# A change to a kernel

A Trainium2 kernel in Tile. Each change is traced through the code before it is run; then its result is given, and at the end why.

## The inputs

From the reference program:

~~~python
kernel_name = 'mk_gnn_ffn_d1_gnn_r16_d39c63'
~~~

The reference program's inputs, by name, type and shape:

~~~text
x: float32 [6250, 256]
src: int32 [100000]
dst: int32 [100000]
L0_gnn_W: float32 [256, 256]
L0_gnn_att_src: float32 [8, 32]
L0_gnn_att_dst: float32 [8, 32]
L0_gnn_bias: float32 [256]
L0_gnn_W_res: float32 [256, 256]
L0_gnn_ln1_g: float32 [256]
L0_gnn_ln1_b: float32 [256]
L0_gnn_ln2_g: float32 [256]
L0_gnn_ln2_b: float32 [256]
L0_gnn_ffn_w1: float32 [256, 1024]
L0_gnn_ffn_b1: float32 [1024]
L0_gnn_ffn_w2: float32 [1024, 256]
L0_gnn_ffn_b2: float32 [256]
L0_ffn_Wr: float32 [256, 8]
L0_ffn_br: float32 [8]
L0_ffn_ln_g: float32 [8, 256]
L0_ffn_ln_b: float32 [8, 256]
L0_ffn_W1: float32 [8, 256, 1024]
L0_ffn_b1: float32 [8, 1024]
L0_ffn_W2: float32 [8, 1024, 256]
L0_ffn_b2: float32 [8, 256]
~~~

## The kernel

This version passes the check below. Parts that the changes do not touch are left out, as marked.

~~~python
from contextlib import ExitStack, nullcontext
import concourse.bass as bass
import concourse.tile as tile
from concourse import mybir
from concourse._compat import with_exitstack
from concourse.masks import make_identity
F32 = mybir.dt.float32
BF16 = mybir.dt.bfloat16
I32 = mybir.dt.int32
U32 = mybir.dt.uint32
AF = mybir.ActivationFunctionType
ALU = mybir.AluOpType
# ... lines 13 to 15 left out
P = 128
# ... lines 17 to 20 left out
G = 4
W32 = 32
BIG = float(1 << 20)
ROOM = {"PE": 7.5, "DVE": 7.6, "ACT": 5.0, "POOL": 2.6, "SP": 1e9}
EDGES = {"PE": 1.3, "DVE": 2.0}
BEHIND = {"PE": 0.5, "DVE": 1.4}
ROOM_AFTER = {"PE": 3.9, "DVE": 3.5, "ACT": 3.5, "POOL": 2.6, "SP": 1e9}
QUEUE = 40.0
def other_path(tc, env):
    nc = tc.nc
    (NT, NP, H, HD, D, DA, DT, ET, NE) = (env[k] for k in
                                          ("NT", "NP", "H", "HD", "D", "DA", "DT", "ET", "NE"))
# ... lines 33 to 36 left out
        env[k] for k in ("acc_lo", "acc_hi", "KHI", "abp", "srct", "dstt", "ident", "pcol", "jrow",
                         "zeros"))
    with ExitStack() as octx:
        op = octx.enter_context(tc.tile_pool(name="op", bufs=1))
        ops = octx.enter_context(tc.tile_pool(name="ops", bufs=1, space=PSUM))
        before = op.tile([P, P], F32, name="before")
# ... lines 43 to 64 left out
            same = op.tile([P, P], F32, name="same")
# ... lines 66 to 116 left out
        nc.sync.dma_start(accd[NP:, :], zeros[:, :DA])
        with tc.For_i(0, NT) as t:
            hb = op.tile([P, DT], F32, name="hb")
            nc.sync.dma_start(hb, tab_s[bass.ds(t * P, P), :])
            ab = op.tile([P, DA], F32, name="ab")
# ... lines 122 to 126 left out
        with tc.For_i(0, ET) as i:
# ... lines 128 to 130 left out
            ge = op.tile([P, 2 * H], F32, name="ge")
            gather(gh, tab_s, ci[:, 0:1])
            gather(ga, tab_a, ci[:, 0:1])
            gather(ge, tab_e, ci[:, 1:2])
            nc.vector.tensor_add(ga, ga, ge[:, :H])
            nc.vector.scalar_tensor_tensor(ga, ga, SLOPE, ga, op0=ALU.mult, op1=ALU.max)
            nc.vector.tensor_sub(ga, ga, ge[:, H:])
            msg = op.tile([P, DA], F32, name="omsg")
# ... lines 139 to 142 left out
            po = ops.tile([P, DA], F32, name="po")
            nc.tensor.matmul(po, same, msg, start=True, stop=True)
            so = op.tile([P, DA], F32, name="so")
# ... lines 146 to 153 left out
def gnn_moe_kernel(
    ctx: ExitStack,
# ... lines 156 to 181 left out
):
    nc = tc.nc
    N, D = x.shape
    H, HD = att_src.shape
    NE = src.shape[0]
    F = ffn_w1.shape[1]
    E = Wr.shape[1]
    KD = D // P
    KF = F // P
    NT = -(-N // P)
    NP = NT * P
    LAST = N - (NT - 1) * P
    DA = D + H
# ... lines 195 to 199 left out
    while EP < ET:
# ... lines 201 to 207 left out
        groups.append((EP, m))
        EP += G * m
    NQ = len(groups)
    NW = NQ * G
    runs = []
    for q, (t0, m) in enumerate(groups):
        if not runs or runs[-1][1] != m:
            runs.append([q, m, t0, 0, 0])
# ... lines 216 to 221 left out
    BT = 256
    BJ = BT // P
    NB = (2 * N + E * (BT - 1)) // BT
    NS = min(NB, -(-(2 * N + E * BT // 2) // BT))
    NF = min(NS, -(-2 * N // BT) + 1)
    AHEAD = 3
    NX = NB + NS - NF + AHEAD
    turn_of = list(range(NF - (NS - NF)))
    for i in range(NS - NF):
        turn_of += [NF - (NS - NF) + i, NF + i]
    turn_of += range(NS, NX)
# ... lines 233 to 239 left out
    GHI = min([q for q in range(NQ) if groups[q][0] * P >= edge], default=NQ)
# ... lines 241 to 248 left out
    cp = ctx.enter_context(tc.tile_pool(name="const", bufs=1))
    dp = ctx.enter_context(tc.tile_pool(name="dram", bufs=1, space=DRAM))
    rp = ctx.enter_context(tc.tile_pool(name="route", bufs=1))
    gnn = ctx.enter_context(ExitStack())
    gp = gnn.enter_context(tc.tile_pool(name="gnn", bufs=1))
# ... lines 254 to 264 left out
    accd = dp.tile([NP + P, DA], F32, name="accd")
    acc_lo = gp.tile([P, KHI + 2, DA], F32, name="acc_lo")
    hi_pool = ctx.enter_context(ExitStack())
    acc_hi = hi_pool.enter_context(tc.tile_pool(name="hi", bufs=1, side="right")).tile(
        [P, NT + 1 - KHI, DA], F32, name="acc_hi")
# ... lines 270 to 275 left out
    gdp = gnn.enter_context(tc.tile_pool(name="gdp", bufs=2))
    before = gnn.enter_context(ExitStack())
    op_ = before.enter_context(tc.tile_pool(name="before", bufs=1, side="right"))
# ... lines 279 to 286 left out
    PR_B1, PR_G, PR_B = 0, E * KF, E * KF + E * KD
    PR_FB1 = PR_B + E * KD
    PR_L1G, PR_L1B = PR_FB1 + KF, PR_FB1 + KF + KD
# ... lines 290 to 311 left out
    after = cp.tile([P, P], F32, name="after")
# ... lines 313 to 327 left out
    pe = cp.tile([P, E, KF + 2 * KD], F32, name="pe")
# ... lines 329 to 333 left out
    def first_group(t):
        share = min(1.0, (t * P / N) ** 0.5)
        e = NE * share - 5.0 * (NE * share * (1.0 - share)) ** 0.5
        return max([q for q in range(NQ) if groups[q][0] * P <= e], default=0)
# ... lines 338 to 393 left out
    with ExitStack() as actx:
        ap_ = actx.enter_context(tc.tile_pool(name="a1", bufs=1, side="right"))
        aw = actx.enter_context(tc.tile_pool(name="aw", bufs=3, side="right"))
        aps = actx.enter_context(tc.tile_pool(name="aps", bufs=2, space=PSUM))
        ap1 = actx.enter_context(tc.tile_pool(name="ap1", bufs=1, space=PSUM))
# ... lines 399 to 446 left out
        for r0, w, c0 in ((PR_B1, KF, 0), (PR_G, KD, KF), (PR_B, KD, KF + KD)):
# ... lines 448 to 483 left out
        for i0, (t0, t1) in enumerate(sets):
# ... lines 485 to 498 left out
            xt = aw.tile([P, G, KD, P], F32, name="xt", bufs=2)
            for j in range(n):
# ... lines 501 to 511 left out
                for k in range(KD):
                    nc.scalar.activation(xt[:, j, k, :], tp[:, k, :], AF.Identity,
# ... lines 514 to 516 left out
                for k in range(KD):
                    nc.tensor.matmul(ph, xt[:, j, k, :], wc[:, k, :], start=k == 0,
# ... lines 519 to 530 left out
            nc.sync.dma_start(xt_d[t0:t1].rearrange("t p c -> p t c"),
                              xt[:, :n].rearrange("p t k c -> p t (k c)"))
# ... lines 533 to 560 left out
        red = ap_.tile([P, 1], F32, name="red")
        nc.vector.tensor_sub(tmp[:, :, 1:], drf[:, :, 1:], drf[:, :, :P - 1])
        nc.vector.memset(tmp[:, :, 0:1], 0.0)
        nc.vector.tensor_reduce(red, tmp.rearrange("p c e -> p (c e)"), axis=AX.X, op=ALU.min)
        nc.vector.tensor_scalar(bad[:, 2:3], red, 0.0, None, op0=ALU.is_lt)
# ... lines 566 to 607 left out
        first = wb[:, :NW].rearrange("p (q j) -> p q j", j=G)
        gi = ap_.tile([P, NQ], I32, name="gi")
        kff = ap_.tile([P, NQ], F32, name="kff")
        nc.vector.tensor_copy(gi, first[:, :, 0])
# ... lines 612 to 621 left out
        nc.vector.tensor_scalar(kff, kff, float(P), None, op0=ALU.mult)
        sn = ap_.tile([P, NQ], F32, name="sn")
        for j in range(G):
            q = slice(j * W32, (j + 1) * W32)
            nc.vector.tensor_scalar(sn[q], first[q, :, j], pcol[q], float(-j * W32), op0=ALU.add,
# ... lines 627 to 630 left out
        nc.vector.tensor_sub(sn, first[:, :, 0], kff)
# ... lines 632 to 639 left out
        nc.vector.scalar_tensor_tensor(limit, first[:, :, 0], P - 0.5, limit, op0=ALU.add,
                                       op1=ALU.min)
        wl = ap_.tile([P, NW], F32, name="wl")
        nc.vector.scalar_tensor_tensor(
            wl.rearrange("p (q j) -> p q j", j=G), first, W32 - 0.5,
# ... lines 645 to 654 left out
        nc.vector.tensor_reduce(red, real, axis=AX.X, op=ALU.max)
        nc.vector.tensor_scalar(bad[:, 3:4], red, 0.0, None, op0=ALU.is_gt)
        nc.vector.tensor_sub(real[:, 1:], endt[:, 0, 1:], endt[:, 1, :EP - 1])
        nc.vector.memset(real[:, 0:1], 0.0)
        nc.vector.tensor_reduce(red, real, axis=AX.X, op=ALU.min)
        nc.vector.tensor_scalar(bad[:, 4:5], red, 0.0, None, op0=ALU.is_lt)
        badr = ap_.tile([P, 1], F32, name="badr")
        nc.vector.tensor_reduce(badr, bad, axis=AX.X, op=ALU.max)
        pc = ap1.tile([P, 1], F32, name="pb")
        nc.tensor.matmul(pc, ones, badr, start=True, stop=True)
        good = ap_.tile([P, 1], F32, name="good")
        nc.vector.tensor_scalar(good, pc, 0.5, None, op0=ALU.is_lt)
        nc.vector.tensor_scalar(other, pc, 0.5, None, op0=ALU.is_gt)
        stmp = lrf.rearrange("p c e -> p (c e)")[:, :EP]
        nc.vector.tensor_scalar(stmp, srct, float(DUMMY), good, op0=ALU.subtract, op1=ALU.mult)
        nc.vector.tensor_scalar(srce, stmp, float(DUMMY), None, op0=ALU.add)
        for c in range(NCW - 1, max(CHI, NCW - 2) - 1, -1):
            fetch_nodes(c, ap_, 2)
        split_rows(ap_)
    with tc.If(nc.values_load(other[0:1, 0:1], min_val=0, max_val=1) > 0):
        other_path(tc, locals())
    before.close()
    gw = gnn.enter_context(tc.tile_pool(name="gw", bufs=1))
    w1_sb = gw.tile([P, KD, F], F32, name="w1_sb")
    w2_sb = gw.tile([P, KF, D], F32, name="w2_sb")
# ... lines 680 to 688 stand in the diff
    edges = gnn.enter_context(ExitStack())
    bg = edges.enter_context(tc.tile_pool(name="bg", bufs=4))
    bw = edges.enter_context(tc.tile_pool(name="bw", bufs=2))
    bps = edges.enter_context(tc.tile_pool(name="bps", bufs=1, space=PSUM))
    right = ctx.enter_context(ExitStack())
    live = {}
    def step_tiles(s, a):
        q, i = order[s]
        t0, m = groups[q]
        return a[:, t0:t0 + G * m].rearrange("p (j m) -> p j m", m=m)[:, :, i]
    def fetch(s):
        gs = bg.tile([P, G, DT], F32, name="gs")
        q, i = order[s]
        t0, m = groups[q]
        for j in range(G):
            t = t0 + j * m + i
            nc.gpsimd.indirect_dma_start(
                out=gs[:, j, :], out_offset=None, in_=tab_s,
                in_offset=bass.IndirectOffsetOnAxis(ap=srce[:, t:t + 1], axis=0))
        live[s, "gs"] = gs
    def spread(s):
        q, i = order[s]
        oh = bw.tile([P, G, W32], F32, name="oh", bufs=6)
# ... lines 712 to 715 left out
        if i == 0:
            qd = bw.tile([P, G, 2 * H], F32, name="qd", bufs=3)
# ... lines 718 to 721 left out
    def turn_spread(s):
        po = cps.tile([P, KD, 2 * P], F32, name="pt", bufs=2)
        nc.tensor.transpose(po[:, 0, :P], live[s, "oh"].rearrange("p j r -> p (j r)"), ident)
        oht = bw.tile([P, P], F32, name="oht")
        nc.scalar.activation(oht, po[:, 0, :P], AF.Copy)
        live[s, "oht"] = oht
    def give(s):
# ... lines 729 to 731 left out
        fac = bw.tile([P, G * 2 * H], F32, name="fac")
        nc.scalar.activation(fac, pz, AF.Copy)
        live[s, "pz"] = fac
    def weigh(s):
        gs = live.pop((s, "gs"))
        ww = bw.tile([P, G, 2 * H], F32, name="ww")
        nc.vector.tensor_tensor(ww, gs[:, :, D:],
                                live.pop((s, "pz")).rearrange("p (j c) -> p j c", j=G), op=ALU.mult)
        msg = bw.tile([P, G, DA], F32, name="msg")
# ... lines 741 to 746 left out
    def add_tiles(s):
        q, i = order[s]
        last = i == groups[q][1] - 1
        oh, msg = live.pop((s, "oh")), live.pop((s, "msg"))
        if i == 0:
            live[q, "pl"] = bps.tile([P, DA], F32, name="pl")
        pl = live[q, "pl"]
        for j in range(G):
            nc.tensor.matmul(pl[j * W32:(j + 1) * W32, :], oh[:, j, :], msg[:, j, :],
                             start=i == 0, stop=last)
        if last:
            part = bw.tile([P, DA], F32, name="part")
            nc.scalar.activation(part, pl, AF.Copy)
            live[q, "part"] = part
    def behind_group(f):
        def g(s):
            q, i = order[s]
            if i == groups[q][1] - 1:
                f(q)
        return g
    @behind_group
    def place(q):
        oh2 = bw.tile([P, P], F32, name="oh2")
        nc.vector.tensor_scalar(oh2, jrow[:, :P], snloc[:, q:q + 1], None, op0=ALU.is_equal)
        live[q, "oh2"] = oh2
    @behind_group
    def add_nodes(q):
# ... lines 774 to 780 stand in the diff
    @behind_group
    def sum_up(q):
        half = acc_hi if q >= GHI else acc_lo
        k = nc.vector.value_load(kfi[0:1, q:q + 1], min_val=0, max_val=half.shape[1] - 2)
        to = half[:, bass.ds(k, 2), :]
        nc.vector.tensor_add(to, to, live.pop((q, "p2")))
    STAGES = ((sum_up, 6), (weigh, 3), (give, 2), (add_tiles, 4), (place, 4), (turn_spread, 1),
              (spread, 0), (add_nodes, 5), (fetch, 0))
    LASTST = 6
    class Task:
        def __init__(self, fn, eng, cost, deps=(), take=None, free=None):
            self.fn, self.eng, self.cost, self.take, self.free = fn, eng, cost, take, free
            self.deps = []
            for d in deps:
                d, gap = d if isinstance(d, tuple) else (d, None)
                if gap is None:
                    gap = 0 if d.eng == eng == "DVE" else 1
                self.deps.append((d, gap))
            self.step = None
    pending, urgent = [], []
    held = []
    def task(*a, **k):
        t = Task(*a, **k)
        if urgent:
            pending.insert(urgent[0], t)
            urgent[0] += 1
        else:
            pending.append(t)
        return t
    def run_tasks(s, room):
        more = True
        while more:
            more = False
            for t in list(pending):
                if ((t.take and held.count(t.take) == 2) or room[t.eng] <= 0.0
                        or any(d.step is None or d.step + gap > s for d, gap in t.deps)):
                    continue
                pending.remove(t)
                t.step = s
                room[t.eng] -= t.cost
                if t.take:
                    held.append(t.take)
                if t.free:
                    held.remove(t.free)
                t.fn()
                more = True
    def back(tasks, n):
        return tasks[-n:][:1] if len(tasks) >= n else []
    def turn(src, to, env, scale=None):
        n = env["n"]
        pt = cps.tile([P, KD, 2 * P], F32, name="pt", bufs=2)
        for j in range(n):
            for k in range(KD):
                nc.tensor.transpose(pt[:, k, j * P:(j + 1) * P], src[:, j, k * P:(k + 1) * P],
                                    ident)
        xt = cw.tile([P, KD, 2 * P], F32, name=f"turned_{to}")
        if scale is None:
            nc.scalar.activation(xt[:, :, :n * P], pt[:, :, :n * P], AF.Copy)
        else:
            for k in range(KD):
                nc.scalar.activation(xt[:, k, :n * P], pt[:, k, :n * P], AF.Identity,
                                     bias=scale[:, KD + k:KD + k + 1], scale=scale[:, k:k + 1])
        env[to] = xt
    def up(c, env, w1, func, b):
        W = env["n"] * P
        if c % 2 == 0:
            env["ph"] = cps.tile([P, 2, 2 * P], F32, name="ph", bufs=2)
        ph = env["ph"]
        for k in range(KD):
# ... lines 850 to 856 stand in the diff
        if j == 0 and c0 == 0:
            env["py"] = cps.tile([P, 2, D], F32, name="py", bufs=2)
        if c0 == 0 and "row" in env:
            nc.tensor.matmul(env["py"][:, j, :], one3, env["row"], start=True, stop=False)
# ... lines 861 to 874 stand in the diff
            for c in range(0, KF, 2):
                dn.append(task(lambda j=j, c=c: down(j, c, c + 2, env, w2()), "PE", 0.92,
                               [(dn[-1], 0)] if dn else [ups[-1], *more2],
                               take=None if dn else "py"))
        if not urgent:
            before = [t for t in waiting if t.step is None]
            for t in before:
                pending.remove(t)
            every = KF // len(before) if before else 1
            for i, t in enumerate(before):
                pending.insert(pending.index(ups[min((i + 1) * every, KF) - 1]) + 1, t)
            waiting[:] = dn
# ... lines 887 to 892 stand in the diff
    topi = rp.tile([P, NT, 8], U32, name="topi")
    slots = [rp.tile([P, NT], I32, name=f"slot{k}") for k in range(2)]
    xes = {}
    def load_nodes(t0, n, env):
        xin = cw.tile([P, 2, D], F32, name="xin", bufs=3)
        res = cw.tile([P, 2, D], F32, name="res")
        full = min(t0 + n, NT - 1) if LAST < P else t0 + n
        if full < t0 + n:
            nc.vector.memset(xin[:, n - 1, :], 0.0)
        if full > t0:
            nc.sync.dma_start(xin[:, :full - t0, :],
                              x[t0 * P:full * P, :].rearrange("(t p) d -> p t d", p=P))
        if full < t0 + n:
            nc.sync.dma_start(xin[:LAST, n - 1, :], x[(NT - 1) * P:N, :])
        nc.sync.dma_start(res[:, :n],
                          res_d[t0 * P:(t0 + n) * P, :].rearrange("(t p) d -> p t d", p=P))
        env["xin"], env["res"] = xin, res
    def divide(t0, n, env):
        a = acc_lo[:, t0:t0 + n, :] if t0 <= KHI else acc_hi[:, t0 - KHI:t0 - KHI + n, :]
        if t0 == KHI:
            nc.vector.tensor_tensor(a, a, acc_hi[:, 0:n, :], op=ALU.add)
        rd = cw.tile([P, 2, H], F32, name="rd")
        nc.vector.reciprocal(rd[:, :n], a[:, :, D:])
        av_ = a[:, :, :D].rearrange("p t (h d) -> p t h d", h=H)
        nc.vector.tensor_tensor(av_, av_, rd[:, :n, :, None].to_broadcast([P, n, H, HD]),
                                op=ALU.mult)
        res = env["res"]
        nc.vector.tensor_add(res[:, :n], res[:, :n], a[:, :, :D])
    def norm_out(n, env):
        o = env["res"]
        mv = cw.tile([P, 2, 2], F32, name="mvc")
        r = cw.tile([P, 2], F32, name="rc")
        for j in range(n):
            bn(cw, mv[:, j, :], o[:, j, :])
        rstd(cw, r[:, :n], mv[:, :n, 1], EPS)
        nm = cw.tile([P, 2], F32, name="nm")
        nc.vector.scalar_tensor_tensor(nm[:, :n], mv[:, :n, 0], -1.0, r[:, :n], op0=ALU.mult,
                                       op1=ALU.mult)
        env["nm"], env["r"] = nm, r
    def norm_rows(n, env):
        for j in range(n):
            oj = env["res"][:, j, :]
# ... lines 935 to 942 stand in the diff
        xn = env["xin"]
        nc.vector.tensor_add(xn[:, :n], xn[:, :n], env["py"][:, :n])
    def norm_new(t0, n, env):
        for j in range(n):
            bn(cw, mv3[:, t0 + j, :], env["xin"][:, j, :])
        v = mv3[:, t0:t0 + n, 1]
        rr = cw.tile([P, 2], F32, name="rr", bufs=4)
        nb = cw.tile([P, 2], F32, name="nb", bufs=4)
        vv = cw.tile([P, 4], F32, name="vv", bufs=4)
        rs = cw.tile([P, 4], F32, name="rs", bufs=4)
        for i, e in enumerate((EPS2, EPS)):
            nc.vector.tensor_scalar(vv[:, i * n:(i + 1) * n], v, e, None, op0=ALU.add)
        rsqrt(cw, rs[:, :2 * n], vv[:, :2 * n])
        nc.vector.tensor_mul(rr[:, :n], rs[:, :n], rs[:, n:2 * n])
        nc.vector.tensor_mul(rr[:, :n], rr[:, :n], vv[:, :n])
        nc.vector.scalar_tensor_tensor(nb[:, :n], mv3[:, t0:t0 + n, 0], -1.0, rs[:, :n],
                                       op0=ALU.mult, op1=ALU.mult)
        env["rr"], env["nb"], env["rs"] = rr, nb, rs
    def store_new(t0, n, env):
        for j in range(n):
# ... lines 963 to 966 left out
    def place_of(u):
        return units[u + 1][1] if u % 2 == 0 and u + 1 < len(units) else 0
    def make_normed(n, env, u):
        if u % 2 == 0:
            xes[u // 2] = cw.tile([P, 4, DX], F32, name="xe")
        xe = xes[u // 2][:, place_of(u):place_of(u) + 2, :D]
        for j in range(n):
            nc.scalar.activation(xe[:, j, :], env["xin"][:, j, :], AF.Identity,
                                 bias=env["nb"][:, j:j + 1], scale=env["rs"][:, j:j + 1])
        env["xe"] = xe
    def logits(n, env):
        pl = cps.tile([P, 2, 2 * P], F32, name="ph", bufs=2)[:, 0, :]
        for j in range(n):
            for k in range(KD):
                nc.tensor.matmul(pl[:, j * E:(j + 1) * E], env["rt"][:, k, j * P:(j + 1) * P],
                                 wr_sb[:, k, :], start=k == 0, stop=k == KD - 1)
        lt = cw.tile([P, 2 * E], F32, name="lt")
        nc.scalar.activation(lt[:, :n * E], pl[:, :n * E], AF.Copy)
        env["pl"] = lt
    def choose(t0, n, env):
        for j in range(n):
            lg = cw.tile([P, E], F32, name="lg")
            nc.vector.scalar_tensor_tensor(lg, env["pl"][:, j * E:(j + 1) * E],
                                           env["rr"][:, j:j + 1], br_bc, op0=ALU.mult,
                                           op1=ALU.add)
# ... lines 992 to 998 stand in the diff
    def first_product(n, env):
        py = cps.tile([P, 2, D], F32, name="py", bufs=2)
        for j in range(n):
            nc.tensor.matmul(py[:, j, :], one3, brow[:, 0, :], start=True, stop=False)
            for k in range(KD):
                nc.tensor.matmul(py[:, j, :], env["xt"][:, j, k, :], wres[:, k, :], start=False,
# ... lines 1005 to 1011 stand in the diff
        nc.sync.dma_start(res_d[t0 * P:(t0 + n) * P, :].rearrange("(t p) d -> p t d", p=P),
                          env["rg"][:, :n])
# ... lines 1014 to 1020 stand in the diff
        ab = task(lambda: take_product(n, env), "ACT", 0.3 * n,
                  [pr, *[(d, 0) for d in back(firsts, 2)]], free="py")
        firsts.append(task(lambda: store_first(t0, n, env), "SP", 0.0, [ab]))
    stores, loads, turned, added, normed, chosen_, scattered = [], [], [], [], [], [], []
    def node_loads(u):
        t0, n, _ = units[u]
        env = {"n": n, "row": brow[:, 1, :]}
        loads.append(task(lambda: load_nodes(t0, n, env), "SP", 0.0,
                          [(firsts[u], 0), *[(d, 0) for d in back(turned, 2) + back(added, 2)
                                             + back(normed, 3) + back(stores, 3)]]))
        return env
    def node_unit(u, env):
        t0, n, _ = units[u]
# ... lines 1034 to 1043 stand in the diff
        stores.append(task(lambda: store_new(t0, n, env), "SP", 0.0, [(tk, 2)]))
        free = scattered[u - 4] + scattered[u - 3] if u >= 4 and u % 2 == 0 else []
        mn = task(lambda: make_normed(n, env, u), "ACT", 0.55 * n,
                  [nn, *[(d, 0) for d in free]])
        tn = task(lambda: turn(env["xe"], "rt", env), "PE", 0.3 * n,
                  [mn, *[(d, 0) for d in back(chosen_, 2)]])
        lo = task(lambda: logits(n, env), "PE", 0.9 * n, [tn])
        ch = task(lambda: choose(t0, n, env), "DVE", 0.65 * n, [lo])
        turned.append(turns[-1])
        normed.append(mn)
        added.append(ao)
        chosen_.append(ch)
        if t0 == KHI:
            last_hi.append(dv)
        return ch
    ecap = cp.tile([P, E], F32, name="ecap")
    nc.vector.tensor_scalar(ecap, jrow[:, :E], float(CAP), None, op0=ALU.mult)
    cnt = rp.tile([P, E], F32, name="cnt")
    nfull = rp.tile([P, E], F32, name="nfull")
    listed = rp.tile([P, 1], F32, name="listed")
    total = rp.tile([P, 1], I32, name="total")
# ... lines 1065 to 1073 left out
    def mark(t0, n, env):
# ... lines 1075 to 1077 left out
        for k in range(2):
# ... lines 1079 to 1081 left out
            oh.append(o)
# ... lines 1083 to 1096 left out
    def append(t0, n, env, c):
        xe, ex = xes[c], env["less"]
        w0 = cw.tile([P, 4], F32, name="w0")
        nc.vector.tensor_scalar(w0[:, :n], ex[:, :n], 1.0, None, op0=ALU.add)
        nc.vector.reciprocal(w0[:, :n], w0[:, :n])
        nc.vector.tensor_copy(xe.bitcast(I32)[:, :n, D], number[:, t0:t0 + n])
        nc.vector.tensor_copy(xe[:, :n, D + 1], topi[:, t0:t0 + n, 0])
        nc.vector.tensor_mul(xe[:, :n, D + 2], ex[:, :n], w0[:, :n])
        nc.vector.tensor_sub(xe[:, :n, D + 3], w0[:, :n], xe[:, :n, D + 2])
    def count(env):
        pr = cps.tile([P, 2, 2 * P], F32, name="ph", bufs=2)[:, 0, :]
        m = env["m"].rearrange("p e t -> p (e t)")
        nc.tensor.matmul(pr[:, :4 * E], after, m, start=True, stop=True)
        nc.tensor.matmul(pr[:, 4 * E:8 * E], ones, m, start=True, stop=True)
        rt = cw.tile([P, 2, 4 * E], F32, name="counts", bufs=1)
        nc.scalar.activation(rt.rearrange("p a e -> p (a e)"), pr[:, :8 * E], AF.Copy)
        env["pr"] = rt
    def rank(t0, n, env):
        pr = env["pr"]
        pos = cw.tile([P, E, 4], F32, name="pos")
        incl = cw.tile([P, E, 4], F32, name="incl")
        flat = [a.rearrange("p e t -> p (e t)") for a in (pos, incl)]
        nc.vector.tensor_tensor_scan(flat[1], seg4.rearrange("p e t -> p (e t)"), pr[:, 1], 0.0,
                                     op0=ALU.mult, op1=ALU.add)
        nc.vector.tensor_tensor(flat[0], pr[:, 0], flat[1], op=ALU.add)
        nc.vector.tensor_sub(flat[0], flat[0], pr[:, 1])
        off = cw.tile([P, E], F32, name="off")
        nc.vector.tensor_add(off, cnt, ecap)
        nc.vector.tensor_tensor(pos, pos, off[:, :, None].to_broadcast([P, E, 4]), op=ALU.add)
        for k in range(2):
            o = env["oh"][k]
            nc.vector.tensor_mul(o[:, :, :n], o[:, :, :n], pos[:, :, :n])
            sf = cw.tile([P, 4], F32, name="sf")
            nc.vector.tensor_reduce(sf[:, :n], o[:, :, :n].rearrange("p e t -> p t e"), axis=AX.X,
# ... lines 1131 to 1136 stand in the diff
        nf = cw.tile([P, 2, E], F32, name="nf", bufs=1)
        new = cw.tile([P, 2, E], F32, name="new", bufs=1)
        if final:
            for i, more in enumerate((BT // 2 - 1, BT - 1)):
                nc.vector.tensor_scalar(ci[:, i], cnt, float(more), None, op0=ALU.add)
        else:
            nc.vector.tensor_copy(ci[:, 0], cnt)
        nc.vector.tensor_scalar(ci[:, :m], ci[:, :m], BT.bit_length() - 1, None,
                                op0=ALU.arith_shift_right)
        nc.vector.tensor_copy(nf[:, :m], ci[:, :m])
        nc.vector.tensor_sub(new[:, 0], nf[:, 0], nfull)
        if final:
            nc.vector.tensor_sub(new[:, 1], nf[:, 1], nf[:, 0])
        flat = new.rearrange("p m e -> p (m e)")[:, :m * E]
        end = cw.tile([P, 2 * E], F32, name="end", bufs=1)[:, :m * E]
        nc.vector.tensor_tensor_scan(end, ones[:, :m * E], flat, 0.0, op0=ALU.mult, op1=ALU.add)
        nc.vector.tensor_scalar(end, end, listed, None, op0=ALU.add)
        start = cw.tile([P, 2 * E], F32, name="start", bufs=1)[:, :m * E]
        nc.vector.tensor_sub(start, end, flat)
        rb = cw.tile([P, 2 * E], F32, name="rb", bufs=1)[:, :m * E]
        nc.vector.tensor_sub(rb[:, :E], nfull, start[:, :E])
        if final:
            nc.vector.tensor_sub(rb[:, E:], nf[:, 0], start[:, E:])
        for i in range(m):
            r = rb[:, i * E:(i + 1) * E]
            nc.vector.scalar_tensor_tensor(r, r, float(BT), ecap, op0=ALU.mult, op1=ALU.add)
        pos = jrow[:, lo:hi]
        if final:
            assert lo <= NF
            pos = cw.tile([P, n], F32, name="posb", bufs=1)
            more = cw.tile([P, 1], F32, name="more")
            nc.vector.tensor_copy(pos, jrow[:, lo:hi])
            nc.vector.tensor_scalar(more, end[:, E - 1:E], NF + 0.5, float(-(NS - NF)),
                                    op0=ALU.is_gt, op1=ALU.mult)
            nc.vector.tensor_scalar(pos[:, NS - lo:], pos[:, NS - lo:], more, None, op0=ALU.add)
            nc.vector.scalar_tensor_tensor(
                pos[:, NF - lo:NS - lo], more[:, 0:1].to_broadcast([P, NS - NF]), BIG,
                pos[:, NF - lo:NS - lo], op0=ALU.mult, op1=ALU.add)
# ... lines 1175 to 1184 stand in the diff
        nc.vector.tensor_sub(is_, is_, ge)
# ... lines 1186 to 1192 stand in the diff
            i_ = is_[:, :, i * E:(i + 1) * E]
            nc.vector.tensor_tensor(i_, i_, jrow[:, None, :E].to_broadcast([P, n, E]), op=ALU.mult)
        nc.vector.tensor_reduce(red, is_, axis=AX.X, op=ALU.add)
        nc.vector.tensor_add(ebf[:, lo:hi], ebf[:, lo:hi], red)
        nc.vector.tensor_copy(rowi[:, lo:hi], rowf[:, lo:hi])
        nc.vector.tensor_copy(ebi[:, lo:hi], ebf[:, lo:hi])
        if not final:
            nc.vector.tensor_copy(nfull, nf[:, 0])
            nc.vector.tensor_scalar(listed, end[:, E - 1:E], float(begun), None, op0=ALU.max)
            nc.vector.tensor_add(start, cnt, ecap)
            nc.vector.tensor_copy(endi, start)
    placed, blanks = {u: [] for u in range(NT)}, []
    between = cp.tile([P, 1], F32, name="between")
    def scatter(u, j):
        t = units[u][0] + j
        n = rows(t)
        for k in range(2):
            st = nc.gpsimd.indirect_dma_start(
                out=xs, out_offset=bass.IndirectOffsetOnAxis(ap=slots[k][:n, t:t + 1], axis=0),
                in_=xes[u // 2][:n, place_of(u) + j, :], in_offset=None)
            tc.add_to_no_dep_group("slots", st.ins)
            placed[u].append(st.ins)
            for i in blanks:
                tc.add_manual_dep(st.ins, i.name, mybir.DependencyInfo(
                    mybir.DependencyClass.Sync, mybir.DependencyReason.DATA),
                    reason="the zeros come first")
            tc.declare_no_dep(st.ins, group="slots", reason="each token has slots of its own")
            nc.gpsimd.memset(between, 0.0)
    def clear(e):
# ... lines 1222 to 1226 left out
        blanks.append(st.ins)
    def chunk_tasks(us, final, before_final):
        t0, n = units[us[-1]][0], sum(units[u][1] for u in us)
        env = {}
        mk = task(lambda: mark(t0, n, env), "DVE", 0.9, [chosen_[u] for u in us])
        we = task(lambda: weight(t0, n, env), "ACT", 2.8, [mk])
        ad = task(lambda: append(t0, n, env, us[0] // 2), "DVE", 1.0, [we])
        co = task(lambda: count(env), "PE", 0.6, [mk])
        rk = task(lambda: rank(t0, n, env), "DVE", 2.6, [co])
# ... lines 1236 to 1241 left out
        assert final or hi <= NF + 1
        li = task(lambda: enlist(lo, hi, final, begun), "DVE", 3.6, [rk])
        sc = []
        for u in us:
            scattered.append([task(lambda u=u, j=j: scatter(u, j), "POOL", 2.6,
                                   [rk, ad, (stores[u], 0), *[(d, 0) for d in cleared]])
                              for j in range(units[u][1])])
            sc += scattered[-1]
        if before_final:
            cleared.extend([task(lambda e=e: clear(e), "SP", 0.0, [li]) for e in range(E)])
        if final:
            final_list.append(li)
        sure.append((begun, us[-1] + 1, [*sc, li]))
    def load_weights(b, env):
        e = nc.sync.value_load(ebi[0:1, b:b + 1], min_val=0, max_val=E - 1)
        w1b = moew[env["pool"]].tile([P, KD, F], F32, name="w1b")
        nc.sync.dma_start(w1b, W1[bass.ds(e, 1)].rearrange("e (k p) f -> p (e k) f", p=P))
        env["w1"] = w1b
    def load_seconds(b, env):
        e = nc.sync.value_load(ebi[0:1, b:b + 1], min_val=0, max_val=E - 1)
        ew = moew[env["pool"]]
        w2b = ew.tile([P, KF, D], F32, name="w2b")
        b2b = ew.tile([P, D], F32, name="b2b")
        nc.sync.dma_start(w2b, W2[bass.ds(e, 1)].rearrange("e (c p) d -> p (e c) d", p=P))
        nc.sync.dma_start(b2b, b2[bass.ds(e, 1), :].to_broadcast([P, D]))
        env["w"] = env["w1"], w2b, b2b
    def load_block(b, env):
# ... lines 1269 to 1273 left out
        if b < NS:
            for u, i in ((u, i) for u in placed for i in placed[u]):
                if u < env["units"]:
# ... lines 1277 to 1282 left out
    def load_params(b, env):
        e = nc.vector.value_load(ebi[0:1, b:b + 1], min_val=0, max_val=E - 1)
        pc = cw.tile([P, 1, KF + 2 * KD], F32, name="pc", bufs=3)
# ... lines 1286 to 1296 left out
    def finish(env):
        yb = cw.tile([P, 2, D], F32, name="yb", bufs=3)
        n = env["n"]
        nc.vector.tensor_tensor(yb[:, :n], env["py"][:, :n],
                                env["w"][2][:, None, :].to_broadcast([P, n, D]), op=ALU.add)
        env["yb"] = yb
    def weigh_block(env):
        for j in range(env["n"]):
            nc.scalar.activation(env["yb"][:, j, :], env["yb"][:, j, :], AF.Copy,
                                 scale=env["wt"][:, j:j + 1])
    def give_back(b, j, env):
        st = nc.gpsimd.indirect_dma_start(
            out=out, out_offset=bass.IndirectOffsetOnAxis(ap=tos[:, b, j:j + 1], axis=0),
            in_=env["yb"][:, j, :], in_offset=None, compute_op=ALU.add, bounds_check=N - 1,
            oob_is_err=False)
        tc.add_to_no_dep_group("given", st.ins)
        for i in env.setdefault("back", []):
            tc.declare_no_dep(st.ins, i, reason="a block holds a token once")
        env["back"].append(st.ins)
    def block_loads(i):
        b = turn_of[i]
# ... lines 1318 to 1327 stand in the diff
        env["lw2"] = task(lambda: load_seconds(b, env), "SP", 0.0,
                          [env["lw"], *[blocks[j] for j in user]])
        env["lx"] = task(lambda: load_block(b, env), "SP", 0.0, [*needs, *free])
        env["lp"] = task(lambda: load_params(b, env), "DVE", 0.4, [needs[-1], *free])
        ahead.append((b, env))
    def block_unit(b, env):
        n = env["n"]
        no = task(lambda: note(b, env), "DVE", 0.6,
                  [(env["lx"], 2), *[(d, 0) for d in back(stored, 4)]])
        dn = net(env, lambda: env["xb"], [(env["lx"], 2), env["lp"]], lambda: env["w1"],
                 lambda: env["w"][1], AF.Gelu, lambda: env["pc"][:, 0, :],
                 more=[(env["lw"], 2)], scale=lambda: env["pc"][:, 0, KF:],
                 more2=[(env["lw2"], 2)])
        firsts_up.append(ups_[-1])
        fi = task(lambda: finish(env), "DVE", 0.35 * n, [dn, *[(d, 0) for d in back(stored, 3)]],
                  free="py")
        wb_ = task(lambda: weigh_block(env), "ACT", 0.45 * n, [fi, no])
        for j in range(n):
            wb_ = task(lambda j=j: give_back(b, j, env), "POOL", 2.6, [wb_])
        stored.append(wb_)
        blocks.append(fi)
        notes.append(no)
    units = [(t, 2) for t in range(NT - 2, 0, -2)]
    if NT % 2:
        units.append((0, 1))
    units = [(t, n, order.index((first_group(t), groups[first_group(t)][1] - 1)))
             for t, n in units]
    assert all(first_group(t) >= GHI for t, n, f in units if t > KHI)
# ... lines 1356 to 1360 left out
    blocks, stored, cleared, sure, chunked, moew, last_hi, ahead = [], [], [], [], [0], [], [], []
    pools = []
    EARLY = 10
    final_list, there = [], None
    LATER = {6: (w1_sb, ffn_w1.rearrange("(k p) f -> p k f", p=P)),
             7: (l2g_bc, ln2_g[None, :].to_broadcast([P, D])),
             9: (w2_sb, ffn_w2.rearrange("(c p) d -> p c d", p=P))}
    s, u, since, was_nodes, loaded = 0, 0, [], False, {}
    with tc.manual_schedule():
        nc.sync.dma_start(xs[E * CAP:, :].rearrange("(p r) d -> p r d", r=2),
                          blank[:, None, :].to_broadcast([P, 2, DX]))
        while s < NG + LASTST or pending or u < len(units) or len(blocks) < NS:
            for g in range(s, min(s + EARLY, NG)):
                if chunk_of[order[g][0]] not in gds:
                    fetch_nodes(chunk_of[order[g][0]])
            for f, d in STAGES:
                if 0 <= s - d < NG:
                    f(s - d)
            if s in LATER:
                nc.scalar.dma_start(*LATER[s])
            if s == NG + LASTST:
                edges.close()
# ... lines 1383 to 1396 stand in the diff
                if (u < len(units) and units[u][2] <= s - LASTST
                        and not (ahead and was_nodes)):
                    was_nodes = True
                    if u == len(units) - 1:
                        urgent.append(0)
                    if u not in loaded:
                        loaded[u] = node_loads(u)
                    node_unit(u, loaded[u])
                    since.append(u)
                    u += 1
                    if u < min(len(units), len(firsts)):
                        loaded[u] = node_loads(u)
                    if u % 2 == 0 or u == len(units):
                        chunk_tasks(since, u == len(units), u == len(units) - 1)
                        since = []
                    urgent.clear()
                elif ahead:
                    was_nodes = False
                    block_unit(*ahead.pop(0))
                else:
                    break
# ... lines 1418 to 1425 left out
            if there is None and final_list and final_list[0].step is not None and len(blocks) > NS - 2:
                there = nc.values_load(total[0:1, 0:1], min_val=0, max_val=NX)
        if NS < NX:
            with tc.If(there > NS):
                while pending or len(blocks) < NX:
                    nb = len(blocks) + len(ahead)
                    if len(ahead) < 2 and nb < NX:
                        block_loads(nb)
                    if ahead:
                        block_unit(*ahead.pop(0))
# ... lines 1436 to 1442 left out
def kernel(**inputs):
# ... lines 1444 to 1450 left out
    for name in _INS:
        a = _np.ascontiguousarray(inputs[name])
        arrays[f"in_{name}_dram"] = a
        args.append(nc.dram_tensor(f"in_{name}_dram", a.shape, _mybir.dt.from_np(a.dtype), kind="ExternalInput").ap())
    for i, (shape, dtype) in enumerate(_OUTS):
        dt = _mybir.dt.from_np(_np.dtype(dtype))
        args.append(nc.dram_tensor(f"out_{i}_dram", shape, dt, kind="ExternalOutput").ap())
# ... lines 1458 to 1462 left out
~~~

## The check

Each version is built for the chip and then run in the instruction-level simulator with its race detector on. The run must end, and the outputs must be finite and agree with the reference within bounds. A version can fail by a data race, a semaphore race, a deadlock, NaN or inf, wrong values, a read of memory that it has not written, or a refusal by the build. The simulator fills memory that was never written with NaN and refuses most reads of bytes that still belong to an earlier tile. Tile gives a tile its slot at its first write; tiles of one tag take their slots in the order in which the code first writes them, while other ready work may be reordered; a deadlock over slots is found when the kernel is built.

## Change 1, to the kernel above

~~~diff
--- before.py
+++ after.py
@@ -680,9 +680,10 @@
     nc.scalar.dma_start(wr_sb, Wr.rearrange("(k p) e -> p k e", p=P))
     br_bc = bcast(br[None, :], "br_bc", E, gw)
     l2g_bc = gw.tile([P, D], F32, name="l2g_bc")
-    first_ = ctx.enter_context(ExitStack())
-    fp = first_.enter_context(tc.tile_pool(name="first", bufs=2, side="right"))
-    wres = fp.tile([P, KD, D], F32, name="wres", bufs=1)
+    ew0 = gnn.enter_context(tc.tile_pool(name="moew1", bufs=1))
+    early = ew0.tile([P, KD, F], F32, name="w1b").rearrange("p k (i c) -> p (k i) c", c=2 * D)
+    assert KD * F == 8 * D and P * KD == D
+    wres = ew0.tile([P, KF, D], F32, name="w2b")[:, :KD, :]
     nc.scalar.dma_start(wres, W_res.rearrange("(k p) d -> p k d", p=P))
     cw = gnn.enter_context(tc.tile_pool(name="cw", bufs=2))
     cps = gnn.enter_context(tc.tile_pool(name="cps", bufs=1, space=PSUM))
@@ -774,7 +775,7 @@
         part, oh2 = live.pop((q, "part")), live.pop((q, "oh2"))
         p2 = cps.tile([P, KD, 2 * P], F32, name="pt", bufs=2).rearrange("p k c -> p (k c)")[:, :DA]
         nc.tensor.matmul(p2, oh2, part, start=True, stop=True)
-        added = bw.tile([P, 2, DA], F32, name="added")
+        added = bw.tile([P, 2, DA], F32, name="added", bufs=1)
         for b in range(2):
             nc.scalar.activation(added[:, b, :], p2, AF.Copy, scale=here[:, b, q:q + 1])
         live[q, "p2"] = added
@@ -850,7 +851,7 @@
             nc.tensor.matmul(ph[:, c % 2, :W], w1[:, k, c * P:(c + 1) * P], env["in"][:, k, :W],
                              start=k == 0, stop=k == KD - 1)
         for e in range(c - 1, c + 1) if c % 2 else ():
-            ht = cw.tile([P, 2 * P], F32, name="ht", bufs=2 * KF)
+            ht = cw.tile([P, 2 * P], F32, name="ht", bufs=3 * KF // 2)
             nc.scalar.activation(ht[:, :W], ph[:, e % 2, :W], func, bias=b[:, e:e + 1], scale=1.0)
             env["ht", e] = ht
     def down(j, c0, c1, env, w2):
@@ -861,14 +862,16 @@
         for c in range(c0, c1):
             nc.tensor.matmul(env["py"][:, j, :], env["ht", c][:, j * P:(j + 1) * P], w2[:, c, :],
                              start=c == 0 and "row" not in env, stop=c == KF - 1)
-    turns, downs_, ups_ = [], [], []
+    turns, downs_, ups_, dns = [], [], [], []
     waiting = []
     def net(env, src, deps, w1, w2, func, b, more=(), scale=None, more2=()):
         n = env["n"]
         tn = task(lambda: turn(src(), "in", env, scale and scale()), "PE", 0.3 * n,
                   [*deps, *[(d, 0) for d in back(ups_, 2)]])
         free = [(d, 0) for d in back(downs_, 2)]
-        ups = [task(lambda c=c: up(c, env, w1(), func, b()), "PE", 0.46 * n, [tn, *more, *free])
+        last = dns[-1][-KF // 2:] if dns else []
+        ups = [task(lambda c=c: up(c, env, w1(), func, b()), "PE", 0.46 * n,
+                    [tn, *more, *free, *[(d, 0) for d in last[:max(0, (c + 1) // 2 - KF // 4)]]])
                for c in range(KF)]
         dn = []
         for j in range(n):
@@ -887,6 +890,7 @@
         turns.append(tn)
         ups_.append(ups[-1])
         downs_.append(dn[-1])
+        dns.append(dn)
         return dn[-1]
     mv3 = rp.tile([P, NT, 2], F32, name="mv3")
     top = rp.tile([P, NT, 8], F32, name="top")
@@ -935,8 +939,8 @@
             nc.scalar.activation(oj, oj, AF.Identity, bias=env["nm"][:, j:j + 1],
                                  scale=env["r"][:, j:j + 1])
     def add_out(n, env):
-        o = cw.tile([P, 2, D], F32, name="o", bufs=1)
-        nc.vector.tensor_tensor(o[:, :n], env["res"][:, :n],
+        o = env["res"]
+        nc.vector.tensor_tensor(o[:, :n], o[:, :n],
                                 l2g_bc[:, None, :].to_broadcast([P, n, D]), op=ALU.mult)
         nc.vector.tensor_add(env["xin"][:, :n], env["xin"][:, :n], o[:, :n])
     def take_up(t0, n, env):
@@ -992,7 +996,7 @@
             nc.vector.max(top[:, t0 + j, :], lg)
             nc.vector.max_index(topi[:, t0 + j, :], top[:, t0 + j, :], lg)
     def load_first(t0, n, env):
-        xt = fp.tile([P, 2, KD, P], F32, name="xtf")
+        xt = early[:, env["u"] % 2, :].rearrange("p (t k c) -> p t k c", t=2, k=KD)
         nc.sync.dma_start(xt[:, :n].rearrange("p t k c -> p t (k c)"),
                           xt_d[t0:t0 + n].rearrange("t p c -> p t c"))
         env["xt"] = xt
@@ -1005,7 +1009,7 @@
                                  stop=k == KD - 1)
         env["py"] = py
     def take_product(n, env):
-        rg = fp.tile([P, 2, D], F32, name="rg")
+        rg = early[:, 2 + env["u"] % 2, :].rearrange("p (t d) -> p t d", t=2)
         nc.scalar.activation(rg[:, :n], env["py"][:, :n], AF.Copy)
         env["rg"] = rg
     def store_first(t0, n, env):
@@ -1014,7 +1018,7 @@
     firsts, first_loads = [], []
     def first_unit(u):
         t0, n, _ = units[u]
-        env = {}
+        env = {"u": u}
         first_loads.append(task(lambda: load_first(t0, n, env), "SP", 0.0,
                                 [(d, 0) for d in back(firsts, 2)]))
         pr = task(lambda: first_product(n, env), "PE", 0.95 * n, [(first_loads[-1], 2)], take="py")
@@ -1034,10 +1038,10 @@
         dv = task(lambda: divide(t0, n, env), "DVE", 0.85 * n, [loads[u]])
         no = task(lambda: norm_out(n, env), "DVE", 0.6 * n + 1.9, [dv])
         nr = task(lambda: norm_rows(n, env), "ACT", 0.5 * n, [no])
-        ao = task(lambda: add_out(n, env), "DVE", 0.7 * n, [nr])
         dn = net(env, lambda: env["res"], [nr], lambda: w1_sb, lambda: w2_sb,
                  AF.Gelu_apprx_tanh, lambda: prm[:, PR_FB1:PR_FB1 + KF],
                  scale=lambda: prm[:, PR_L2G:PR_L2G + 2 * KD])
+        ao = task(lambda: add_out(n, env), "DVE", 0.7 * n, [turns[-1]])
         tk = task(lambda: take_up(t0, n, env), "DVE", 0.35 * n, [dn, ao], free="py")
         nn = task(lambda: norm_new(t0, n, env), "DVE", 0.6 * n + 2.6,
                   [tk, *[(d, 0) for d in back(chosen_, 3)]])
@@ -1131,6 +1135,7 @@
                                     op=ALU.add)
             nc.vector.tensor_copy(slots[k][:, t0:t0 + n], sf[:, :n])
         nc.vector.tensor_add(cnt, cnt, incl[:, :, 3])
+    LIST = 46
     def enlist(lo, hi, final, begun):
         n, m = hi - lo, 1 + final
         ci = cw.tile([P, 2, E], I32, name="ci", bufs=1)
@@ -1175,10 +1180,9 @@
             nc.vector.tensor_sub(total_f, end[:, m * E - 1:], more)
             nc.vector.tensor_copy(total, total_f)
         bs = pos[:, :, None].to_broadcast([P, n, m * E])
-        is_ = cw.tile([P, n * m * E], F32, name="is_", bufs=1).rearrange(
-            "p (n e) -> p n e", n=n)
-        ge = cw.tile([P, n * m * E], F32, name="ge", bufs=1).rearrange(
-            "p (n e) -> p n e", n=n)
+        assert n * m <= LIST
+        is_, ge = (cw.tile([P, LIST * E], F32, name=a, bufs=1)[:, :n * m * E].rearrange(
+            "p (n e) -> p n e", n=n) for a in ("is_", "ge"))
         nc.vector.tensor_tensor(is_, bs, start[:, None, :].to_broadcast([P, n, m * E]),
                                 op=ALU.is_ge)
         nc.vector.tensor_tensor(ge, bs, end[:, None, :].to_broadcast([P, n, m * E]), op=ALU.is_ge)
@@ -1186,7 +1190,7 @@
         nc.vector.scalar_tensor_tensor(ge, bs, float(BT), rb[:, None, :].to_broadcast([P, n, m * E]),
                                        op0=ALU.mult, op1=ALU.add)
         nc.vector.scalar_tensor_tensor(ge, ge, float(-E * CAP), is_, op0=ALU.add, op1=ALU.mult)
-        red = cw.tile([P, n], F32, name="redb", bufs=1)
+        red = cw.tile([P, LIST], F32, name="redb", bufs=1)[:, :n]
         nc.vector.tensor_reduce(red, ge, axis=AX.X, op=ALU.add)
         nc.vector.tensor_add(rowf[:, lo:hi], rowf[:, lo:hi], red)
         for i in range(m):
@@ -1318,10 +1322,9 @@
         env = {"n": 1 if NF <= b < NS else 2}
         env["units"], needs = next((u, d) for n, u, d in sure if n > b)
         free = [(d, 0) for d in blocks[i - 3:i - 2] + notes[i - 3:i - 2]] if i >= 3 else []
-        env["pool"] = 1 if len(moew) > 1 and 1 not in pools[-2:] else 0
-        user = [j for j in range(i) if pools[j] == env["pool"]][-2 + env["pool"]:][:1]
-        if env["pool"] == 0 and pools.count(0) < 2:
-            user = []
+        used = [max((j for j in range(i) if pools[j] == p), default=-1) for p in range(len(moew))]
+        env["pool"] = used.index(min(used))
+        user = [j for j in used if j == min(used) and j >= 0]
         pools.append(env["pool"])
         env["lw"] = task(lambda: load_weights(b, env), "SP", 0.0,
                          [needs[-1], *[firsts_up[j] for j in user]])
@@ -1383,14 +1386,13 @@
                 moew.append(gnn.enter_context(tc.tile_pool(name="moew3", bufs=1)))
             if len(firsts) < len(units) and len(firsts) <= s + 1:
                 first_unit(len(firsts))
-            if len(firsts) == len(units) and firsts[-1].step is not None and fp:
-                first_.close()
-                fp = None
-            if last_hi and last_hi[0].step is not None and not moew and not fp:
+            if len(firsts) == len(units) and firsts[-1].step is not None and not moew:
+                moew.append(ew0)
+            if last_hi and last_hi[0].step is not None and len(moew) == 1:
                 hi_pool.close()
-                moew.append(ctx.enter_context(tc.tile_pool(name="moew", bufs=2, side="right")))
+                moew.append(ctx.enter_context(tc.tile_pool(name="moew2", bufs=1, side="right")))
             nb = len(blocks) + len(ahead)
-            if moew and len(ahead) < 1 + len(moew) and nb < NS and any(n > turn_of[nb]
+            if len(ahead) < len(moew) and nb < NS and any(n > turn_of[nb]
                                                                        for n, _, _ in sure):
                 block_loads(nb)
             while sum(t.cost for t in pending if t.eng == "PE") < QUEUE:
~~~

### Trace

1. The diff, hunk by hunk.
 - `first` (right side, two buffers) goes. `moew1` (`ew0`, left, `bufs=1`) holds `early` under tag `w1b` and `wres` under tag `w2b`.
 - `added` in `bw` goes to one buffer.
 - `ht` goes from `2 * KF` to `3 * KF // 2` buffers.
 - `dns` is new, and each `up` from up 5 on gains dependencies on the last net's downs.
 - `add_out` scales `env["res"]` in place, and its task now follows `turns[-1]`.
 - `load_first` and `take_product` use views of `early`; `env` carries `u`.
 - `enlist` gives `is_`, `ge` and `redb` a fixed `LIST`.
 - Pool choice in `block_loads` becomes least recently used.
 - `moew` becomes `ew0`, `moew2`, `moew3`, one buffer each.

2. Shapes. `assert KD * F == 8 * D and P * KD == D` gives F = 8·128 = 1024, so KF = 8. The `pt` tile `[P, KD, 2 * P]` serves as one bank of 512 fp32 with KD = 2, so D = 256. `early` is [128, 2, 1024]; with c = 512, i = 2, and the stride of k is 1024 = 2·512, so (k i) merges to four rows of 512. Row `u % 2` splits as t=2, k=2, c=128. Row `2 + u % 2` splits as t=2, d=256. Both fit, and `wres` is the first two of eight rows of a `w2b` tile.

3. Is a half of `early` overwritten too soon? Unit 0 loads row 0 and writes row 2; unit 1 uses rows 1 and 3; unit 2 returns to row 0. `load_first` depends on `back(firsts, 2)`, and so does the `take_product` task, so unit 2's writes are traced after unit 0's matmuls and after its store of `rg`. Tile then adds the waits. Each matmul reads only `env["xt"][:, j]` for j below n, which the DMA wrote under `xt[:, :n]`.

4. Can a block's `w1b` take the slot while `early` is in use? `moew.append(ew0)` needs `firsts[-1].step is not None`. The first units pass their PE, ACT and SP tasks in pending order with the same gaps, so the earlier store is normally traced by then. The new `w1b` tile waits for the release after `early`'s accesses, and `w2b` likewise for `wres`. The `wres` DMA is traced before any product.

5. `added` with one buffer: group q's final step e gives `add_nodes(q)` at e+5 and `sum_up(q)` at e+6. The next group ends at e+1 at the earliest, so its `add_nodes` also falls at e+6. `STAGES` lists `sum_up` first and `add_nodes` near the end, so the read is traced before the next write.

6. `ht`, 12 slots for nets of 8. Ups 0 to 3 write tiles 0..3. The older net's downs are complete by `free`, so at most the last net's 8 are live and 4 fit. Up 5 writes tiles 4 and 5 and needs the last net's tiles 0 and 1 gone: `(6 // 2) - 2 = 1`, so it waits on `last[:1]`. `last` is `dns[-1][-4:]`, the downs of the final j, since dn runs j outermost; its first entry is down(n-1, 0, 2), the last reader of tiles 0 and 1. Up 7 waits on two, releasing 0..3. With n = 1, dn has four entries and `last` is all of them. Up 4 and up 6 add none over their predecessors, but they write no `ht`.

7. Can this make a task cycle? The insertion loop puts before[i] after ups[i] when n=2; up 5 needs before[4], up 7 needs before[5], both placed earlier. An urgent net goes to the front of `pending`, but `run_tasks` skips what is not ready and comes back. Downs wait for `py`, freed by `take_up` or `finish` of earlier nets or by `take_product` of a first unit, none of which needs a later up. Could a later net U write four tiles before V writes its eight? U's `free` is the net before V, so W's tiles are gone: 4 + 8 = 12, and U's up 5 waits on V's first release. Slots come from a free pool, so the count suffices.

8. `add_out` in place. The net's `turn` must read `res` unscaled, as gain and bias are applied from `prm` after the transpose. `ao` depends on `turns[-1]`, taken right after `net` appended this unit's turn, with a gap of one step for PE to DVE. The transposes are traced first, and the DVE write gets a wait. `load_nodes` reuses the slot after `back(turned, 2)` and `back(added, 2)`. `take_up` still needs `[dn, ao]`, so `xin` is complete. The multiply reads and writes the same elements in SBUF, with no shifted overlap.

9. `enlist`: views `[:, :n*m*E]` of the fixed tiles are fully written before `tensor_reduce` reads them; `red[:, :n]` is written by the reduce. `assert n * m <= LIST` rests on `lo` and `hi`, whose values are left out, so nothing printed refutes it.

10. Pools. With M pools, `used` holds each pool's last block or -1. At M = 1, `len(ahead) < 1`, so block i reuses pool 0 with `user` = [i-1], whose unit exists. At M = 3, at most two blocks are ahead; the smallest of three distinct values is at most nb-3, while `len(blocks)` is at least nb-2, so `firsts_up[j]` and `blocks[j]` exist. The tail loop with `len(ahead) < 2` also holds with three pools. `load_weights` follows the last up of the user; `load_seconds` follows its `finish`, which also reads `b2b`. `blocks[i - 3:i - 2]` exists for the same reason.

11. `hi_pool.close()` needs `last_hi` stepped and `len(moew) == 1`. The dv of the unit at KHI is the last divide to use `acc_hi`, as units descend. The removed `not fp` guarded a right-side pool that no longer exists.

12. Space: `moew1` is 8 + 8 + 1 = 17 KiB against 10 KiB for `first` (4 + 4 + 2). `o` returns 2 KiB, `ht` 4 KiB, and `added` about 2 KiB. Growth is small, and `moew2` needs half of the old right-side pool.

13. Blocks may now start before the KHI unit. Their loads still wait on `sure`, which carries scatters and list tasks, and scatters wait on `stores`.

14. The riskiest new access is the ACT write of `ht` 4 and 5 into slots the previous net held, closed by `last[:max(0, (c + 1) // 2 - KF // 4)]`. The left-out bounds of `enlist` and the unsummed total remain small doubts. The forecast is a pass.

Verdict before the run: it passes the check (chance of passing: 82 in 100).

### Result

The version passed the check.

## Why change 1 passed

A near version deadlocked:

~~~text
DeadlockException: Deadlock detected!
Tile ht_7597 (needed by I-7598, InstActivation from kernel.py::855) is waiting for a slot of tag 'ht' (without tag= or offset=, a tile's tag is its name) of pool 'cw' (bufs=12); all of that tag's slots are held by ht_7357, ht_7359, ht_7366, ht_7368, ht_7375, ht_7377, ht_7484, ht_7486, ht_7493, ht_7495, ht_7588, ht_7590.
Tile pt_7684 (needed by I-7685, InstMatmult from kernel.py::777) is waiting for a slot of tag 'pt' (without tag= or offset=, a tile's tag is its name) of pool 'cps' (bufs=2); all of that tag's slots are held by pt_7610, pt_7676.
[cut]
~~~

From that version to this one:

~~~diff
--- before.py
+++ after.py
@@ -863,5 +863,5 @@
             nc.tensor.matmul(env["py"][:, j, :], env["ht", c][:, j * P:(j + 1) * P], w2[:, c, :],
                              start=c == 0 and "row" not in env, stop=c == KF - 1)
-    turns, downs_, ups_ = [], [], []
+    turns, downs_, ups_, dns = [], [], [], []
     waiting = []
     def net(env, src, deps, w1, w2, func, b, more=(), scale=None, more2=()):
@@ -870,5 +870,7 @@
                   [*deps, *[(d, 0) for d in back(ups_, 2)]])
         free = [(d, 0) for d in back(downs_, 2)]
-        ups = [task(lambda c=c: up(c, env, w1(), func, b()), "PE", 0.46 * n, [tn, *more, *free])
+        last = dns[-1][-KF // 2:] if dns else []
+        ups = [task(lambda c=c: up(c, env, w1(), func, b()), "PE", 0.46 * n,
+                    [tn, *more, *free, *[(d, 0) for d in last[:max(0, (c + 1) // 2 - KF // 4)]]])
                for c in range(KF)]
         dn = []
@@ -889,4 +891,5 @@
         ups_.append(ups[-1])
         downs_.append(dn[-1])
+        dns.append(dn)
         return dn[-1]
     mv3 = rp.tile([P, NT, 2], F32, name="mv3")
~~~

The place most likely to break was `ht`, cut to `bufs=3 * KF // 2`, which is 12; the message prints `bufs=12`. A net writes KF = 8 tiles, two at each odd `up`. The next net may run four ups while the last net's eight tiles are live: 8 + 4 = 12. Up 5 writes a thirteenth.

The near version lacks only `dns` and the dependency on `last`. Its message shows `ht_7597` waiting with 12 holders. Read in order they fit eight of one net and four of the next, with the fifth wanted; that grouping is likely, since the message does not name nets. The release needs matmuls of `down`, which were then traced behind the blocked activation. `pt_7684` waiting looks like a consequence (likely).

Here `last[:max(0, (c + 1) // 2 - KF // 4)]` gives up 5 one down and up 7 two. `last` starts at the final j's first down, the last reader of tiles 0 and 1. `run_tasks` therefore traces that down before the new write.

The rule comes from the message and the check's statement: a tile gets its slot at its first write, and if all of the tag's slots are held and every release is ordered behind the waiter, none ever comes.

On a chip. No chip run of this version is shown, and a pass in the simulator leaves that open.

The trace in hindsight. Step 6 decided it, with step 7 excluding a task cycle: for n = 2 the inserted down `before[4]` follows `ups[4]` and precedes `ups[5]`, which recounts correctly. The counts 8 + 4 = 12, one down for up 5 and two for up 7 also hold, as do 17 KiB and 10 KiB in step 12.

Step 9 rested on left-out bounds; the build passing settles `assert n * m <= LIST` for these inputs. Step 12 formed no total; the build settles the fit. Step 4's "normally traced by then" was a presumption, and step 10 left out two pools, where the older block is at most nb-2 and `len(blocks)` at least nb-1, so it holds.

To carry over. When a rotating tag's buffer count is cut below two full generations, count the live tiles at each new first write, and check that the last reader which frees the slot is traced before it.
